# A change to a kernel

A Trainium2 kernel in raw Bass. Each change is traced through the code before it is run; then its result is given, and at the end why.

## The inputs

From the reference program:

~~~python
kernel_name = 'mk_flamingo_gated_d1_seqx_r8_191c3a'
~~~

The reference program's inputs, by name, type and shape:

~~~text
x: float32 [64, 128, 128]
ctx_1024: float32 [64, 77, 128]
g_xattn: float32 [1]
g_ffn: float32 [1]
L0_xattn_wq: float32 [128, 128]
L0_xattn_wk: float32 [128, 128]
L0_xattn_wv: float32 [128, 128]
L0_ffn_Wr: float32 [128, 8]
L0_ffn_br: float32 [8]
L0_ffn_W1: float32 [8, 128, 256]
L0_ffn_b1: float32 [8, 256]
L0_ffn_W2: float32 [8, 256, 128]
L0_ffn_b2: float32 [8, 128]
~~~

## The kernel

This version passes the check below. Parts that the changes do not touch are left out, as marked.

~~~python
from contextlib import ExitStack
import concourse.bass as bass
from concourse import mybir
ALU = mybir.AluOpType
ACT = mybir.ActivationFunctionType
AXIS_X = mybir.AxisListType.X
F32 = mybir.dt.float32
BF16 = mybir.dt.bfloat16
U32 = mybir.dt.uint32
EPS = 1e-5
HEAD_ROWS = 32
ATT_LAG = 2
EXPERT_LAG = 7
def upper(ap):
    return ap.bitcast(BF16).rearrange("p (n t) -> p n t", t=2)[:, :, 1]
def due(count):
    return not isinstance(count, int) or count > 0
def flamingo_kernel(nc, x, ctx_t, g_xattn, g_ffn, w_att_t, w_router, b_router, w1, b1, w2, b2, out):
    B, S, D = x.shape
    GROUPS, _, KEYS4 = ctx_t.shape
    NB = B // GROUPS
    KEYS = KEYS4 // NB
    KEYS_E = KEYS + KEYS % 2
    HEADS, DEPTH = 16, D // 16
    PER = 128 // HEAD_ROWS
    HG = HEADS // PER
    E = w_router.shape[1]
    HID = w1.shape[1] // E
    HC = HID // 128
    TOK = NB * S
    VW = 2 * DEPTH + 1
    SCALE = 1.0 / float(DEPTH) ** 0.5
    assert S == 128 and D == 128 and PER * HG == HEADS and E == 2 * NB
    SLOTS = B + EXPERT_LAG + 1
    BODY = 2 * NB
    FIRST = EXPERT_LAG + NB + 1
    LAST = B - NB
    assert (LAST - FIRST) % BODY == 0
    with ExitStack() as stack:
        def sb(name, shape, dt=F32):
            return stack.enter_context(nc.sbuf_tensor(name, shape, dt))
        def sem(name):
            return stack.enter_context(nc.semaphore(name))
# ... lines 44 to 64 left out
        expert_no = sb("expert_no", [128, NB, E])
        x_in = [sb(f"x_in{i}", [128, NB, D]) for i in range(2)]
        ctx_in = [sb(f"ctx_in{i}", [128, NB, KEYS]) for i in range(2)]
        mean_var = sb("mean_var", [128, 2, 2])
        var_eps = sb("var_eps", [128, 2])
        rstd = sb("rstd", [128, 2])
        shift = sb("shift", [128, 2])
        stats1 = sb("stats1", [128, 6])
        xn1 = sb("xn1", [128, D])
        xT1 = sb("xT1", [128, S])
        q_rows = [sb(f"q_rows{i}", [128, HEADS, HEAD_ROWS], BF16) for i in range(2)]
        k_rows = sb("k_rows", [KEYS_E, HEADS, HEAD_ROWS], BF16)
        v_cols = [sb(f"v_cols{i}", [KEYS, HEADS, VW], BF16) for i in range(4)]
        qT = [sb(f"qT{i}", [128, HG, S], BF16) for i in range(2)]
        qmT = sb("qmT", [128, HG, S], BF16)
        kT = [sb(f"kT{i}", [128, HG, PER, KEYS], BF16) for i in range(2)]
        neg_max = sb("neg_max", [128, HEADS])
        probs = [sb(f"probs{i}", [KEYS, PER * S]) for i in range(HG)]
        probs_lo = [sb(f"probs_lo{i}", [KEYS, PER * S], BF16) for i in range(HG)]
        o_sum = sb("o_sum", [128, HEADS, DEPTH])
        o_rden = sb("o_rden", [128, HEADS])
        o_norm = sb("o_norm", [128, HEADS, DEPTH])
        x1 = [sb(f"x1_{i}", [128, NB, D]) for i in range(2)]
        stats2 = sb("stats2", [128, 6])
        xn2 = sb("xn2", [128, D])
        xT2 = [sb(f"xT2_{i}", [128, TOK]) for i in range(2)]
        xT2_rest = [sb(f"xT2_rest{i}", [128, TOK]) for i in range(2)]
        xT2_mid = [sb(f"xT2_mid{i}", [128, TOK], BF16) for i in range(2)]
        xT2_lo = sb("xT2_lo", [128, TOK], BF16)
        logits0 = sb("logits0", [128, NB, E])
        logits = sb("logits", [128, NB, E])
        top8 = sb("top8", [128, NB, 8])
# ... lines 97 to 111 left out
        def bank(name):
            return stack.enter_context(nc.psum_tensor(name, [128, 512], F32))
# ... lines 114 to 116 left out
        y_bank = bank("y")
        o_bank = bank("o")
        bank_a = bank("bank_a")
        bank_b = bank("bank_b")
        W_LOADS = 6
        s_wa = sem("attention_weights_loaded")
# ... lines 123 to 129 left out
        s_zero = sem("k_rows_cleared")
        s_fill = sem("constants_made")
        s_wlo = sem("weights_lo_made")
        s_b2 = sem("b2_split_step")
        s_rstd = sem("rstd_made")
        s_place = sem("gates_placing_step")
        s_gates = sem("gates_made")
        s_mclr = sem("max_rows_cleared")
        s_xlo = sem("xT2_lo_made")
        s_wr = sem("wr_split_step")
        s_st1, s_mv1 = sem("stats1_made"), sem("mean_var1_made")
        s_ve, s_shift = sem("var_eps_made"), sem("shift_made")
        s_qlo, s_klo, s_vlo = sem("q_lo_made"), sem("k_lo_made"), sem("v_lo_made")
        s_kTd = sem("kT_made_by_dve")
        s_max = sem("max_made")
        s_mlo = sem("max_parts_made")
        s_plo = [sem(f"probs_lo_made{h}") for h in range(HG)]
        s_osum, s_orden, s_onorm, s_x1 = sem("o_sum_made"), sem("o_rden_made"), sem("o_norm_made"), sem("x1_made")
        s_st2, s_mv2 = sem("stats2_made"), sem("mean_var2_made")
        s_xrest = sem("xT2_rest_made")
        s_logit0 = sem("logits_summed")
        s_route = sem("routing_step")
        s_gate = sem("gate_step")
        s_acc = sem("expert_added")
        s_tanh = sem("tanh_made")
        s_xn1, s_xn2 = sem("xn1_made"), sem("xn2_made")
        s_xT1 = sem("xT1_made")
        s_qhi, s_khi, s_vhi = sem("q_hi_made"), sem("k_hi_made"), sem("v_hi_made")
        s_qT, s_qmT = sem("qT_made"), sem("qmT_made")
        s_kT = sem("kT_made")
        s_exp = sem("exp_made")
        s_relu = sem("hidden_made")
        s_xT2, s_xmid = sem("xT2_made"), sem("xT2_mid_made")
        s_gexp = sem("gap_exp_made")
        p_xT1, p_q, p_kv, p_qT, p_kT = (sem("pe_" + n) for n in ("xT1", "q", "kv", "qT", "kT"))
        p_max, p_qmT, p_st, p_pv = (sem("pe_" + n) for n in ("max_scores", "qmT", "scores", "values"))
        p_f1, p_f2 = sem("pe_hidden"), sem("pe_expert")
        p_xT2, p_rt = sem("pe_xT2"), sem("pe_router")
        KT_BY_ACT = 2
        ROUTE = 7
        router_out = slice(PER * KEYS, PER * KEYS + NB * 3 * E)
        FILLS_Q0, FILLS_KV, FILLS = 1, 7, 12
        def kt_view(rows):
            return bank_b[:].bitcast(BF16)[rows, 0:HG * 80].rearrange("p (h k) -> p h k", h=HG)[:, :, 0:KEYS]
        def slots(eng, slot):
            for s in range(FIRST):
                slot(s, s, 0)
            with eng.Fori(0, (LAST - FIRST) // BODY) as it:
                for n in range(FIRST, FIRST + BODY):
                    slot(it * BODY + n, n, it)
            for s in range(LAST, SLOTS):
                slot(s, s, 0)
        def active(s, lag):
            return not isinstance(s, int) or 0 <= s - lag < B
        def group_of(n, it, lag):
            return it * (BODY // NB) + (n - lag) // NB
        def group_at(s, n, it, lag):
            if (n - lag) % NB != 0 or not active(s, lag):
                return None
            return group_of(n, it, lag)
        block = stack.enter_context(nc.Block())
        @block.sync
        def _(sp):
            x_g = x.rearrange("(g i) s d -> g s i d", i=NB)
            out_g = out.rearrange("(g i) s d -> g s i d", i=NB)
            ctx_g = ctx_t.rearrange("g d (i k) -> g d i k", i=NB)
            def load(g, par):
                if due(NB * (g - 1)):
                    sp.wait_ge(s_x1, NB * (g - 1))
                sp.dma_start(x_in[par][:], x_g[g]).then_inc(s_x[par], 16)
                if due(NB * (g - 1)):
                    sp.wait_ge(p_kv, NB * (g - 1))
                sp.dma_start(ctx_in[par][:], ctx_g[g]).then_inc(s_ctx[par], 16)
            def store(g):
                sp.wait_ge(s_acc, E * (g + 1))
                sp.dma_start(out_g[g], result[:]).then_inc(s_out, 16)
            load(0, 0)
            sp.dma_start(w_att[:], w_att_t).then_inc(s_wa, 16)
            load(1, 1)
            sp.dma_start(w1_sb[:], w1).then_inc(s_w, 16)
            sp.dma_start(w2_sb[:], w2).then_inc(s_w, 16)
            load(2, 0)
            load(3, 1)
            store(0)
            with sp.Fori(4, GROUPS - 1, 2) as g0:
                load(g0, 0)
                store(g0 - 3)
                load(g0 + 1, 1)
                store(g0 - 2)
            for g in range(GROUPS - 3, GROUPS):
                store(g)
            sp.wait_ge(s_out, 16 * GROUPS)
        @block.tensor
        def _(pe):
            mm = nc.tensor.matmul
            def x1_transpose(b):
                if due(b - 1):
                    pe.wait_ge(s_qmT, b - 1)
                elif due(b):
                    pe.wait_ge(s_qT, b)
                pe.wait_ge(s_xn1, b + 1)
                nc.tensor.transpose(bank_a[:, 0:S], xn1[:], ident[:]).then_inc(p_xT1, 1)
            def project_q(b):
                pe.wait_ge(s_xT1, b + 1)
                mm(bank_a[:, 0:D], xT1[:], wq_sb, start=True, stop=True).then_inc(p_q, 1)
            def project_kv(b, n, it):
                pe.wait_ge(s_ctx[(n // NB) % 2], 16 * (it + n // BODY + 1))
                if due(b):
                    pe.wait_ge(s_kT, b)
                    pe.wait_ge(s_kTd, b)
                mm(bank_b[0:KEYS, 0:2 * D], ctx_in[(n // NB) % 2][:, n % NB, :], wkv_sb,
                   start=True, stop=True).then_inc(p_kv, 1)
            def transpose_q(b, n):
                pe.wait_ge(s_qlo, b + 1)
                if due(b - 1):
                    pe.wait_ge(s_mclr, b - 1)
                view = bank_a[:].bitcast(BF16)
                for h in range(HG):
                    last = nc.tensor.transpose(view[:, h * S:(h + 1) * S],
                                               q_rows[n % 2][:, h * PER:(h + 1) * PER, :], ident_b[:])
                last.then_inc(p_qT, 1)
            def x2_transpose(b, kv_done):
                pe.wait_ge(s_xn2, b + 1)
                if kv_done is not None:
                    pe.wait_ge(s_klo, kv_done)
                    pe.wait_ge(s_vlo, kv_done)
                elif due(b):
                    pe.wait_ge(s_xT2, b)
                    pe.wait_ge(s_kT, B)
                    pe.wait_ge(s_kTd, B)
                nc.tensor.transpose(bank_b[:, 0:S], xn2[:], ident[:]).then_inc(p_xT2, 1)
            def transpose_k(b):
                pe.wait_ge(s_klo, b + 1)
                pe.wait_ge(s_vlo, b + 1)
                if due(b - ATT_LAG):
                    pe.wait_ge(s_xT2, b - ATT_LAG)
                view = bank_b[:].bitcast(BF16)
                for h in range(HG):
                    last = nc.tensor.transpose(view[:, h * 80:h * 80 + KEYS_E],
                                               k_rows[:, h * PER:(h + 1) * PER, :],
                                               ident_b[0:KEYS_E, 0:KEYS_E])
                last.then_inc(p_kT, 1)
            def max_scores(b, n, h):
                pe.wait_ge(s_qT, b + 1)
                pe.wait_ge(s_kT, b + 1)
                pe.wait_ge(s_kTd, b + 1)
                if due(HG * b + h):
                    pe.wait_ge(s_max, HG * b + h)
                mm(max_bank[:, 0:PER * KEYS], qT[n % 2][:, h, :],
                   kT[n % 2][:, h, :, :], start=True, stop=True).then_inc(p_max, 1)
            def transpose_qm(b, n):
                pe.wait_ge(s_mlo, 2 * (b + 1))
                pe.wait_ge(s_qT, min(b + 2, B) if isinstance(b, int) else b + 2)
                view = bank_a[:].bitcast(BF16)
                for h in range(HG):
                    last = nc.tensor.transpose(view[:, h * S:(h + 1) * S],
                                               q_rows[n % 2][:, h * PER:(h + 1) * PER, :], ident_b[:])
                last.then_inc(p_qmT, 1)
            def scores(b, n, h):
                pe.wait_ge(s_qmT, b + 1)
                if due(HG * b + h):
                    pe.wait_ge(s_exp, HG * b + h)
                for j in range(PER):
                    last = mm(score_bank[0:KEYS, j * S:(j + 1) * S], kT[n % 2][:, h, j, :],
                              qmT[:, h, :], start=(j == 0), stop=True, skip_group_check=True)
                last.then_inc(p_st, 1)
            def values(b, n, h):
                if h == 0:
                    if due(b):
                        pe.wait_ge(s_osum, b)
                    if due(b):
                        pe.wait_ge(s_orden, b)
                pe.wait_ge(s_plo[h], b + 1)
                hi = upper(probs[h][:])
                for j in range(PER):
                    head = h * PER + j
                    o = o_bank[:, head * VW:(head + 1) * VW]
                    v = v_cols[n % 4][:, head, :]
                    mm(o, hi[:, j * S:(j + 1) * S], v, start=(head == 0), stop=False,
                       skip_group_check=True)
                    last = mm(o, probs_lo[h][:, j * S:(j + 1) * S], v, start=False, stop=True,
                              skip_group_check=True)
                last.then_inc(p_pv, 1)
            def route(g, s, par):
                pe.wait_ge(s_xlo, NB * (g + 1))
                pe.wait_ge(s_xmid, NB * (g + 1))
                pe.wait_ge(s_wr, 6)
                if active(s, 1):
                    pe.wait_ge(s_max, HG * (s - 1) + 1)
                else:
                    pe.wait_ge(s_max, HG * B)
                if due(g):
                    pe.wait_ge(s_logit0, g)
                pe.wait_ge(s_xT2, NB * (g + 1))
                hi = upper(xT2[par][:])
                for i in range(NB):
                    cut = slice(i * S, (i + 1) * S)
                    o = max_bank[:, router_out][:, i * 3 * E:(i + 1) * 3 * E]
                    mm(o, hi[:, cut], wr3[:], start=(i == 0), stop=False, skip_group_check=True)
                    mm(o, xT2_mid[par][:, cut], wr3[:], start=False, stop=False, skip_group_check=True)
                    last = mm(o, xT2_lo[:, cut], wr3[:], start=False, stop=True, skip_group_check=True)
                last.then_inc(p_rt, 1)
            def hidden_part(t, m, par, g):
                if m == 0:
# ... lines 334 to 339 left out
                o = hidden_bank[m % 2][:]
                w_hi = upper(w1_sb[:])
                mm(o, w_hi[:, cut], upper(xT2[par][:]), start=True, stop=False)
                mm(o, w1_lo[:, cut], upper(xT2[par][:]), start=False, stop=False)
                if m == 0:
                    pe.wait_ge(s_xmid, NB * (g + 1))
                mm(o, w_hi[:, cut], xT2_mid[par][:], start=False, stop=True).then_inc(p_f1, 1)
            def expert_out(e, m, tokens):
                if tokens[0] == 0:
# ... lines 349 to 351 left out
                    if isinstance(e, int) and e == 0:
                        pe.wait_ge(s_b2, 5)
                        pe.wait_ge(s_fill, FILLS)
                    bias = b2_split[:, None, m * D:(m + 1) * D].to_broadcast([96, NB, D])
                    mm(y_bank[:], ones_b[:], bias, start=True, stop=False, skip_group_check=True)
                for i in tokens:
                    cut = slice(i * S, (i + 1) * S)
                    for c in range(HC):
                        k = (HC * m + c) % 4
                        w = slice((HC * m + c) * D, (HC * m + c + 1) * D)
                        last = mm(y_bank[:, cut], hidden[k][:, cut], w2_sb[:, w], start=False,
                                  stop=(c == HC - 1), skip_group_check=True)
                if tokens[-1] == NB - 1:
                    last.then_inc(p_f2, 1)
            def slot(s, n, it):
                a, b, c = active(s, 0), active(s, 1), active(s, ATT_LAG)
# ... lines 368 to 374 left out
                def h_part(k):
                    if f:
                        hidden_part(4 * u + k, 2 * m0 + k, par, group_of(n, it, EXPERT_LAG))
                def y_part(which, tokens):
                    if (prev if which < 0 else f):
                        expert_out(2 * u + which, (m0 + which) % E, tokens)
# ... lines 381 to 431 left out
        def _(act):
            copy = nc.scalar.copy
            def exp_scores(b, n, h):
                act.wait_ge(p_st, HG * b + h + 1)
                if due(HG * (b - 1) + h + 1):
                    act.wait_ge(p_pv, HG * (b - 1) + h + 1)
                nc.scalar.activation(probs[h][:], score_bank[0:KEYS, 0:PER * S], ACT.Exp,
                                     scale=SCALE).then_inc(s_exp, 1)
            def norm(xn, x_rows, col, made, s):
                act.wait_ge(s_shift, s + 2)
                nc.scalar.activation(xn[:], x_rows, ACT.Identity, bias=shift[:, col:col + 1],
                                     scale=rstd[:, col:col + 1]).then_inc(made, 1)
            def norm1(s, n):
                if due(s + 1):
                    act.wait_ge(p_xT1, s + 1)
                norm(xn1, x_in[((n + 1) // NB) % 2][:, (n + 1) % NB, :], 0, s_xn1, s)
            def norm2(s, x_par, x_i):
                if due(s - 3):
                    act.wait_ge(p_xT2, s - 3)
                norm(xn2, x1[x_par][:, x_i, :], 1, s_xn2, s)
            def relu(u, m0, k):
                t, e, m = 4 * u + k, 2 * u + k // HC, m0 + k
                act.wait_ge(p_f1, t + 1)
                if due(e - 1):
                    act.wait_ge(p_f2, e - 1)
                nc.scalar.activation(hidden[m % 4][:], hidden_bank[m % 2][:], ACT.Relu,
                                     bias=b1_sb[:, m:m + 1]).then_inc(s_relu, 1)
            def slot(s, n, it):
# ... lines 460 to 466 left out
                if n == 4:
                    act.wait_ge(s_b2, 2)
                    act.wait_ge(s_fill, FILLS)
                    copy(b2_split[0:1, :], upper(b2_rows[0:1, :])).then_inc(s_b2, 1)
                    copy(b2_split[32:33, :], upper(b2_rest[32:33, :])).then_inc(s_b2, 1)
                    copy(b2_split[64:65, :], b2_rest2[64:65, :]).then_inc(s_b2, 1)
                if f:
                    relu(u, m0, 0)
                if a:
                    act.wait_ge(p_xT1, s + 1)
                    if due(s):
                        act.wait_ge(p_q, s)
                    copy(xT1[:], bank_a[:, 0:S]).then_inc(s_xT1, 1)
                if f:
                    relu(u, m0, 1)
                if c:
                    exp_scores(s - 2, n, 0)
                if a:
# ... lines 485 to 487 left out
                    if n == 0:
                        act.wait_ge(s_fill, FILLS_Q0)
                    if n == 1:
                        act.wait_ge(s_fill, FILLS)
                    q = bank_a[:, 0:D].rearrange("p (h d) -> p h d", h=HEADS)
                    copy(q_rows[n % 2][:, :, 0:2 * DEPTH].rearrange("p h (t d) -> p h t d", t=2),
                         q.unsqueeze(2).to_broadcast([128, HEADS, 2, DEPTH])).then_inc(s_qhi, 1)
                if c:
                    exp_scores(s - 2, n, 1)
                if a:
                    act.wait_ge(p_kv, s + 1)
                    if due(s):
                        act.wait_ge(p_kT, s)
                    if n == 0:
                        act.wait_ge(s_fill, FILLS_KV)
                    k = bank_b[0:KEYS, 0:D].rearrange("p (h d) -> p h d", h=HEADS)
                    k_out = k_rows[0:KEYS, :, 0:4 * DEPTH].rearrange("p h (t d) -> p h t d", t=4)
                    copy(k_out[:, :, 0:4:2, :][:, :, 0:2, :],
                         k.unsqueeze(2).to_broadcast([KEYS, HEADS, 2, DEPTH])).then_inc(s_khi, 1)
                    if due(HG * (s - 3)):
                        act.wait_ge(p_pv, HG * (s - 3))
                    v = bank_b[0:KEYS, D:2 * D].rearrange("p (h d) -> p h d", h=HEADS)
                    copy(v_cols[n % 4][:, :, 0:DEPTH], v).then_inc(s_vhi, 1)
                if c:
                    exp_scores(s - 2, n, 2)
                if f:
                    relu(u, m0, 2)
                if c:
                    exp_scores(s - 2, n, 3)
                if o:
                    norm2(s, x_par, x_i)
                if f:
                    relu(u, m0, 3)
                if gr is not None:
                    act.wait_ge(s_route, ROUTE * gr + 3)
                    nc.scalar.activation(gap_exp[:], top_gap[:], ACT.Exp).then_inc(s_gexp, 1)
                if a:
                    act.wait_ge(p_qT, s + 1)
                    if due(HG * (s - 1)):
                        act.wait_ge(p_max, HG * (s - 1))
                    copy(qT[n % 2][:].rearrange("p h s -> p (h s)"),
                         bank_a[:].bitcast(BF16)[:, 0:HG * S]).then_inc(s_qT, 1)
                if o:
                    act.wait_ge(p_xT2, s - 2)
                    copy(xT2[x_par][:, x_i * S:(x_i + 1) * S], bank_b[:, 0:S]).then_inc(s_xT2, 1)
                if active(s + 1, 0):
                    norm1(s, n)
                if active(s, 1):
                    act.wait_ge(p_qmT, s)
                    if due(HG * (s - 1)):
                        act.wait_ge(p_st, HG * (s - 1))
                    copy(qmT[:].rearrange("p h s -> p (h s)"),
                         bank_a[:].bitcast(BF16)[:, 0:HG * S]).then_inc(s_qmT, 1)
                if a:
# ... lines 542 to 544 left out
                    for j in range(KT_BY_ACT):
                        r = slice(HEAD_ROWS * j, HEAD_ROWS * (j + 1))
                        last = copy(kT[n % 2][r, :, j, :], kt_view(r))
                    last.then_inc(s_kT, 1)
                if o:
                    act.wait_ge(s_xrest, s - 2)
                    copy(xT2_mid[x_par][:, x_i * S:(x_i + 1) * S],
                         xT2_rest[x_par][:, x_i * S:(x_i + 1) * S]).then_inc(s_xmid, 1)
            act.dma_start(gates_in[:, 0:1], g_xattn.partition_broadcast(128)).then_inc(s_gin, 16)
# ... lines 554 to 563 left out
        def _(dve):
            V = nc.vector
            def norm1_stats(b, n, loads):
                dve.wait_ge(s_x[(n // NB) % 2], 16 * loads)
                if due(b):
                    dve.wait_ge(s_mv1, b)
                V.bn_stats(stats1[:], x_in[(n // NB) % 2][:, n % NB, :]).then_inc(s_st1, 1)
            def norm_columns(s):
                return slice(0 if active(s + 1, 0) else 1, 2 if active(s, ATT_LAG + 1) else 1)
            def norm_var(s):
                if active(s + 1, 0):
                    dve.wait_ge(s_mv1, s + 2)
                if active(s, ATT_LAG + 1):
                    dve.wait_ge(s_mv2, s - ATT_LAG)
                if due(s + 1):
                    dve.wait_ge(s_rstd, s + 1)
                cols = norm_columns(s)
                V.tensor_scalar_add(var_eps[:, cols], mean_var[:, cols, 1], EPS).then_inc(s_ve, 1)
            def norm_shift(s):
                dve.wait_ge(s_rstd, s + 2)
                cols = norm_columns(s)
                V.scalar_tensor_tensor(out=shift[:, cols], in0=mean_var[:, cols, 0], scalar=-1.0,
                                       in1=rstd[:, cols], op0=ALU.mult, op1=ALU.mult).then_inc(s_shift, 1)
            def head_max(b, h):
                dve.wait_ge(p_max, HG * b + h + 1)
                if h == 0:
                    if due(b):
                        dve.wait_ge(s_mlo, 2 * b)
                V.tensor_reduce(neg_max[:, h * PER:(h + 1) * PER],
                                max_bank[:, 0:PER * KEYS].rearrange("p (j k) -> p j k", j=PER),
                                AXIS_X, ALU.max, negate=True).then_inc(s_max, 1)
            def add_expert(e, m, par, g):
                dve.wait_ge(p_f2, e + 1)
# ... lines 597 to 604 left out
                for i in range(NB):
                    last = V.scalar_tensor_tensor(
                        out=dst[:, i, :], in0=y_bank[:, i * D:(i + 1) * D], scalar=gates[par][:, i, m:m + 1],
                        in1=src[:, i, :], op0=ALU.mult, op1=ALU.add)
                last.then_inc(s_acc, 1)
            def logits_sum(g, s):
                r0 = ROUTE * g
                dve.wait_ge(p_rt, g + 1)
                if active(s, 1):
                    dve.wait_ge(p_max, HG * (s - 1) + 2)
                if due(r0):
                    dve.wait_ge(s_route, r0)
                V.tensor_reduce(logits0[:], max_bank[:, router_out].rearrange(
                    "p (i t e) -> p i e t", i=NB, t=3), AXIS_X, ALU.add).then_inc(s_logit0, 1)
            def logits_bias(g):
                dve.wait_ge(s_logit0, g + 1)
                if due(g):
                    dve.wait_ge(s_gates, g)
                V.tensor_tensor(logits[:], logits0[:], br_sb[:, None, :].to_broadcast([128, NB, E]),
                                ALU.add).then_inc(s_route, 1)
            def route_max(g):
                for i in range(NB):
                    last = V.max(top8[:, i, :], logits[:, i, :])
                last.then_inc(s_route, 1)
            def route_gap(g):
                dve.wait_ge(s_route, ROUTE * g + 2)
                if due(g):
                    dve.wait_ge(s_gexp, g)
                V.tensor_tensor(top_gap[:], top8[:, :, 1], top8[:, :, 0],
                                ALU.subtract).then_inc(s_route, 1)
            def route_index(g):
                for i in range(NB):
                    last = V.max_index(top8_at[:, i, :], top8[:, i, :], logits[:, i, :])
                last.then_inc(s_route, 1)
            def route_masks(g):
                dve.wait_ge(s_route, ROUTE * g + 5)
                V.tensor_tensor(first[:], expert_no[:], top8_at[:, :, 0:1].to_broadcast([128, NB, E]),
                                ALU.is_equal)
                V.tensor_tensor(second[:], expert_no[:], top8_at[:, :, 1:2].to_broadcast([128, NB, E]),
                                ALU.is_equal).then_inc(s_route, 1)
            def gate_sum(g):
                dve.wait_ge(s_gexp, g + 1)
                V.tensor_scalar_add(gap_one[:], gap_exp[:], 1.0).then_inc(s_route, 1)
            def gate_inverse(g):
                dve.wait_ge(s_route, ROUTE * g + 4)
                V.reciprocal(gap_inv[:], gap_one[:]).then_inc(s_route, 1)
            def gate_first(g):
                dve.wait_ge(s_route, ROUTE * g + 6)
                dve.wait_ge(s_tanh, 1)
                V.tensor_scalar(gate1[:], gap_inv[:], tanh_g[:, 1:2], None, ALU.mult).then_inc(s_gate, 1)
            def gate_second(g):
                dve.wait_ge(s_gate, 2 * g + 1)
                V.tensor_tensor(gate2[:], gate1[:], gap_exp[:], ALU.mult).then_inc(s_gate, 1)
            def split_experts(part):
                half = slice(part * (E * HID // 2), (part + 1) * (E * HID // 2))
                if part == 0:
                    dve.wait_ge(s_w, 16 * W_LOADS)
                V.tensor_tensor(w1_lo[:, half], w1_sb[:, half], upper(w1_sb[:])[:, half], ALU.subtract).then_inc(s_wlo, 1)
            def split_router():
                dve.wait_ge(s_w, 16 * W_LOADS)
                V.tensor_tensor(wr_rest[:], wr_sb[:], upper(wr_sb[:]), ALU.subtract).then_inc(s_wr, 1)
                V.tensor_copy(wr3[:, 0, :], upper(wr_sb[:])).then_inc(s_wr, 1)
                dve.wait_ge(s_wr, 2)
                V.tensor_tensor(wr_rest2[:], wr_rest[:], upper(wr_rest[:]), ALU.subtract).then_inc(s_wr, 1)
                V.tensor_copy(wr3[:, 1, :], upper(wr_rest[:])).then_inc(s_wr, 1)
                dve.wait_ge(s_wr, 4)
                V.tensor_copy(wr3[:, 2, :], wr_rest2[:]).then_inc(s_wr, 2)
            def slot(s, n, it):
# ... lines 673 to 679 left out
                o = active(s, ATT_LAG + 1)
                ob, on = s - ATT_LAG - 1, n - ATT_LAG - 1
                o_par = (on // NB) % 2
                if 3 <= n < 5:
                    split_experts(n - 3)
                if n == 4:
                    split_router()
                if n == 0:
                    dve.wait_ge(s_fill, FILLS)
                if loop or 1 <= u <= B:
                    add_expert(2 * u - 2, (m0 - 2) % E, ((n - 1 - EXPERT_LAG) // NB) % 2,
                               group_of(n, it, EXPERT_LAG + 1))
                if o:
                    dve.wait_ge(p_pv, HG * (ob + 1))
                    if due(ob):
                        dve.wait_ge(s_onorm, ob)
                    heads = o_bank[:, 0:HEADS * VW].rearrange("p (h v) -> p h v", h=HEADS)
                    V.tensor_reduce(o_sum[:], heads[:, :, 0:2 * DEPTH].rearrange("p h (t d) -> p h d t", t=2),
                                    AXIS_X, ALU.add).then_inc(s_osum, 1)
                    V.reciprocal(o_rden[:], heads[:, :, 2 * DEPTH]).then_inc(s_orden, 1)
                ahead = loop or s + 1 < B
                if ahead:
                    norm1_stats(s + 1, n + 1, it + (n + 1) // BODY + 1)
                if o:
                    dve.wait_ge(s_osum, ob + 1)
                    dve.wait_ge(s_orden, ob + 1)
                    if due(ob):
                        dve.wait_ge(s_x1, ob)
                    V.tensor_tensor(o_norm[:], o_sum[:], o_rden[:].unsqueeze(2).to_broadcast(
                        [128, HEADS, DEPTH]), ALU.mult).then_inc(s_onorm, 1)
                if b:
                    head_max(s - 1, 0)
                if o:
                    dve.wait_ge(s_onorm, ob + 1)
                    dve.wait_ge(s_tanh, 1)
                    if on % NB == 0:
                        if due(E * group_of(n, it, ATT_LAG + 1) - 2 * E + 1):
                            dve.wait_ge(s_acc, E * group_of(n, it, ATT_LAG + 1) - 2 * E + 1)
                    V.scalar_tensor_tensor(out=x1[o_par][:, on % NB, :],
                                           in0=o_norm[:].rearrange("p h d -> p (h d)"),
                                           scalar=tanh_g[:, 0:1], in1=x_in[o_par][:, on % NB, :],
                                           op0=ALU.mult, op1=ALU.add).then_inc(s_x1, 1)
                if o:
                    dve.wait_ge(s_x1, ob + 1)
                    if due(ob):
                        dve.wait_ge(s_mv2, ob)
                    V.bn_stats(stats2[:], x1[o_par][:, on % NB, :]).then_inc(s_st2, 1)
                if gr is not None:
# ... lines 728 to 735 left out
                if o:
                    dve.wait_ge(s_st2, ob + 1)
                if (ahead or o) and due(s + 1):
                    dve.wait_ge(s_shift, s + 1)
                if a:
                    dve.wait_ge(s_qhi, s + 1)
                    V.tensor_tensor(q_rows[n % 2][:, :, 2 * DEPTH:3 * DEPTH],
                                    bank_a[:, 0:D].rearrange("p (h d) -> p h d", h=HEADS),
                                    q_rows[n % 2][:, :, 0:DEPTH], ALU.subtract).then_inc(s_qlo, 1)
                if ahead:
                    V.bn_aggr(mean_var[:, 0, :], stats1[:]).then_inc(s_mv1, 1)
# ... lines 747 to 753 left out
                    route_max(gr)
                if (ahead or o) and gr is not None:
                    norm_shift(s)
                if loop or 1 <= u <= B:
                    add_expert(2 * u - 1, (m0 - 1) % E, ((n - 1 - EXPERT_LAG) // NB) % 2,
                               group_of(n, it, EXPERT_LAG + 1))
                if gr is not None:
                    route_gap(gr)
                if (ahead or o) and gr is None:
                    norm_shift(s)
                if a:
                    dve.wait_ge(s_khi, s + 1)
                    dve.wait_ge(s_vhi, s + 1)
                    V.tensor_tensor(k_rows[0:KEYS, :, DEPTH:2 * DEPTH],
                                    bank_b[0:KEYS, 0:D].rearrange("p (h d) -> p h d", h=HEADS),
                                    k_rows[0:KEYS, :, 0:DEPTH], ALU.subtract).then_inc(s_klo, 1)
                if a:
                    V.tensor_tensor(v_cols[n % 4][:, :, DEPTH:2 * DEPTH],
                                    bank_b[0:KEYS, D:2 * D].rearrange("p (h d) -> p h d", h=HEADS),
                                    v_cols[n % 4][:, :, 0:DEPTH], ALU.subtract).then_inc(s_vlo, 1)
                bb, q = s - 1, q_rows[(n - 1) % 2]
                if b:
                    head_max(s - 1, 3)
                if b:
                    dve.wait_ge(s_max, HG * (bb + 1))
                    V.tensor_copy(q[:, :, 3 * DEPTH], upper(neg_max[:])).then_inc(s_mlo, 1)
                    V.tensor_tensor(q[:, :, 3 * DEPTH + 1], neg_max[:], upper(neg_max[:]),
                                    ALU.subtract).then_inc(s_mlo, 1)
                if gr is not None:
                    gate_sum(gr)
                    route_index(gr)
                    gate_inverse(gr)
# ... lines 786 to 788 left out
                if o:
                    cols = slice((on % NB) * S, (on % NB + 1) * S)
                    dve.wait_ge(s_xT2, ob + 1)
                    V.tensor_tensor(xT2_rest[o_par][:, cols], xT2[o_par][:, cols],
                                    upper(xT2[o_par][:])[:, cols], ALU.subtract).then_inc(s_xrest, 1)
                if a:
                    dve.wait_ge(p_kT, s + 1)
                    if due(HG * (s - 1)):
                        dve.wait_ge(p_st, HG * (s - 1))
                    for j in range(KT_BY_ACT, PER):
                        r = slice(HEAD_ROWS * j, HEAD_ROWS * (j + 1))
                        last = V.tensor_copy(kT[n % 2][r, :, j, :], kt_view(r))
                    last.then_inc(s_kTd, 1)
            norm1_stats(0, 0, 1)
            dve.wait_ge(s_st1, 1)
            V.bn_aggr(mean_var[:, 0, :], stats1[:]).then_inc(s_mv1, 1)
            norm_var(-1)
            norm_shift(-1)
            slots(dve, slot)
        @block.gpsimd
        def _(pool):
            G = nc.gpsimd
            def probs_low(b, h):
                pool.wait_ge(s_exp, HG * b + h + 1)
                if due(HG * (b - 1) + h + 1):
                    pool.wait_ge(p_pv, HG * (b - 1) + h + 1)
                G.tensor_tensor(probs_lo[h][:], probs[h][:], upper(probs[h][:]),
                                ALU.subtract).then_inc(s_plo[h], 1)
            def slot(s, n, it):
                c, f = active(s, ATT_LAG), active(s, EXPERT_LAG)
                u = s - EXPERT_LAG
                m0 = 2 * ((n - EXPERT_LAG) % NB)
                x_par, x_i = ((n - 4) // NB) % 2, (n - 4) % NB
                gr = group_at(s, n, it, EXPERT_LAG)
                if n == 2:
                    split_b2()
                if n == 3:
                    split_b2_again()
                if c and due(s - 1):
                    pool.wait_ge(p_qmT, s - 1)
                if active(s, ATT_LAG + 2):
                    pool.wait_ge(s_xmid, s - 3)
                    if x_i == 0:
                        if due(group_of(n, it, ATT_LAG + 2)):
                            pool.wait_ge(p_rt, group_of(n, it, ATT_LAG + 2))
                    cut = slice(x_i * S, (x_i + 1) * S)
                    G.tensor_tensor(xT2_lo[:, cut], xT2_rest[x_par][:, cut], xT2_mid[x_par][:, cut],
                                    ALU.subtract).then_inc(s_xlo, 1)
                if c:
                    G.memset(q_rows[n % 2][:, :, 3 * DEPTH:3 * DEPTH + 2], 0.0).then_inc(s_mclr, 1)
                    probs_low(s - 2, 0)
                norm_rstd(s)
                if c:
                    probs_low(s - 2, 1)
                    probs_low(s - 2, 2)
                    probs_low(s - 2, 3)
                if gr is not None:
                    place_gates(gr, (n - EXPERT_LAG) // NB % 2)
            def place_gates(g, par):
                pool.wait_ge(s_route, ROUTE * g + 7)
                pool.wait_ge(s_gate, 2 * g + 2)
                G.tensor_tensor(first_g[:], first[:], gate1[:].unsqueeze(2).to_broadcast([128, NB, E]),
                                ALU.mult).then_inc(s_place, 1)
                G.tensor_tensor(second_g[:], second[:], gate2[:].unsqueeze(2).to_broadcast([128, NB, E]),
                                ALU.mult).then_inc(s_place, 1)
                pool.wait_ge(s_place, 2 * (g + 1))
                if due(g - 1):
                    pool.wait_ge(s_acc, E * (g - 1))
                G.tensor_tensor(gates[par][:], first_g[:], second_g[:], ALU.add).then_inc(s_gates, 1)
            def split_b2():
                pool.wait_ge(s_w, 16 * W_LOADS)
                G.tensor_tensor(b2_rest[:], b2_rows[:], upper(b2_rows[:]), ALU.subtract).then_inc(s_b2, 1)
            def split_b2_again():
                pool.wait_ge(s_b2, 1)
                G.tensor_tensor(b2_rest2[:], b2_rest[:], upper(b2_rest[:]), ALU.subtract).then_inc(s_b2, 1)
            def norm_rstd(s):
                if active(s + 1, 0) or active(s, ATT_LAG + 1):
                    pool.wait_ge(s_ve, s + 2)
                    if due(s + 1):
                        pool.wait_ge(s_shift, s + 1)
                        pool.wait_ge(s_xn1, min(s + 1, B) if isinstance(s, int) else s + 1)
                    if due(s - ATT_LAG - 1):
                        pool.wait_ge(s_xn2, s - ATT_LAG - 1)
                    cols = slice(0 if active(s + 1, 0) else 1, 2 if active(s, ATT_LAG + 1) else 1)
                    G.tensor_tensor(rstd[:, cols], var_eps[:, cols], power[:, cols], ALU.pow).then_inc(s_rstd, 1)
            G.memset(power[:], -0.5).then_inc(s_power, 1)
            G.memset(ident[:], 0.0).then_inc(s_ident0, 1)
            G.memset(ident_b[:], 0.0).then_inc(s_ident0, 1)
            pool.wait_ge(s_ident0, 2)
            for t in (ident, ident_b):
                G.affine_select(out=t[:], in_=t[:], compare_op=ALU.not_equal, fill=1.0, base=0,
                                pattern=[[-1, 128]], channel_multiplier=1).then_inc(s_ident, 1)
            pool.wait_ge(s_power, 1)
            norm_rstd(-1)
            G.memset(q_rows[0][:], 0.0).then_inc(s_fill, 1)
            G.memset(k_rows[:], 0.0).then_inc(s_zero, 1)
            pool.wait_ge(s_zero, 1)
            G.memset(k_rows[:, :, 3 * DEPTH:3 * DEPTH + 2], 1.0).then_inc(s_fill, 1)
            for t in v_cols:
                G.memset(t[:, :, 2 * DEPTH:VW], 1.0).then_inc(s_fill, 1)
            for t in (kT[0], q_rows[1], kT[1]):
                G.memset(t[:], 0.0).then_inc(s_fill, 1)
            G.memset(ones_b[:], 1.0).then_inc(s_fill, 1)
            G.iota(expert_no[:], pattern=[[0, NB], [1, E]], base=0, channel_multiplier=0,
                   allow_small_or_imprecise_dtypes=True).then_inc(s_fill, 1)
            G.memset(b2_split[:], 0.0).then_inc(s_fill, 1)
            slots(pool, slot)
def kernel(x, ctx_1024, g_xattn, g_ffn, L0_xattn_wq, L0_xattn_wk, L0_xattn_wv, L0_ffn_Wr, L0_ffn_br,
           L0_ffn_W1, L0_ffn_b1, L0_ffn_W2, L0_ffn_b2):
    import numpy as np
    import concourse.bacc as bacc
    from concourse.bass_utils import run_bass_kernel_spmd
    x = np.asarray(x)
    ctx = np.asarray(ctx_1024)
    B, K, D = ctx.shape
    E, _, H = np.asarray(L0_ffn_W1).shape
# ... lines 905 to 916 left out
    arrays = {k: np.ascontiguousarray(v) for k, v in arrays.items()}
    nc = bacc.Bacc("TRN2", target_bir_lowering=False, num_devices=1)
    aps = [nc.dram_tensor(k, v.shape, mybir.dt.from_np(v.dtype), kind="ExternalInput").ap()
           for k, v in arrays.items()]
    out = nc.dram_tensor("out", x.shape, F32, kind="ExternalOutput").ap()
# ... lines 922 to 925 left out
~~~

## The check

Each version is built for the chip and then run in the instruction-level simulator with its race detector on. The run must end, and the outputs must be finite and agree with the reference within bounds. A version can fail by a data race, a semaphore race, a deadlock, NaN or inf, wrong values, a read of memory that it has not written, or a refusal by the build. The simulator fills memory that was never written with NaN and refuses most reads of bytes that still belong to an earlier tile. The race detector takes semaphore waits and drains, with what follows from them, as order. Queue order serves between TensorE's matmuls and transposes, except in the row-tile case below; on another engine it does not order a compute instruction's write after an earlier compute instruction's read, whatever the distance. It also counts as data races, when nothing orders them, two engines on one PSUM bank and 32-partition quadrant, reads included; two matmuls from different row tiles of one tiling mode into one bank and quadrant; and two Pool instructions in which different Q7 cores both read or both write the same 16 partitions, the cores being counted from each operand's start partition. A wait on an engine's compute instruction covers its earlier compute instructions. Most reads of SBUF or PSUM bytes last written under another tensor's name are refused, padding included.

## Change 1, to the kernel above

~~~diff
--- before.py
+++ after.py
@@ -28,7 +28,7 @@
     HID = w1.shape[1] // E
     HC = HID // 128
     TOK = NB * S
-    VW = 2 * DEPTH + 1
+    VW = DEPTH + 1
     SCALE = 1.0 / float(DEPTH) ** 0.5
     assert S == 128 and D == 128 and PER * HG == HEADS and E == 2 * NB
     SLOTS = B + EXPERT_LAG + 1
@@ -74,14 +74,12 @@
         xT1 = sb("xT1", [128, S])
         q_rows = [sb(f"q_rows{i}", [128, HEADS, HEAD_ROWS], BF16) for i in range(2)]
         k_rows = sb("k_rows", [KEYS_E, HEADS, HEAD_ROWS], BF16)
-        v_cols = [sb(f"v_cols{i}", [KEYS, HEADS, VW], BF16) for i in range(4)]
+        v_cols = [sb(f"v_cols{i}", [KEYS, HEADS, VW]) for i in range(4)]
         qT = [sb(f"qT{i}", [128, HG, S], BF16) for i in range(2)]
         qmT = sb("qmT", [128, HG, S], BF16)
         kT = [sb(f"kT{i}", [128, HG, PER, KEYS], BF16) for i in range(2)]
         neg_max = sb("neg_max", [128, HEADS])
         probs = [sb(f"probs{i}", [KEYS, PER * S]) for i in range(HG)]
-        probs_lo = [sb(f"probs_lo{i}", [KEYS, PER * S], BF16) for i in range(HG)]
-        o_sum = sb("o_sum", [128, HEADS, DEPTH])
         o_rden = sb("o_rden", [128, HEADS])
         o_norm = sb("o_norm", [128, HEADS, DEPTH])
         x1 = [sb(f"x1_{i}", [128, NB, D]) for i in range(2)]
@@ -139,12 +137,11 @@
         s_wr = sem("wr_split_step")
         s_st1, s_mv1 = sem("stats1_made"), sem("mean_var1_made")
         s_ve, s_shift = sem("var_eps_made"), sem("shift_made")
-        s_qlo, s_klo, s_vlo = sem("q_lo_made"), sem("k_lo_made"), sem("v_lo_made")
+        s_qlo, s_klo = sem("q_lo_made"), sem("k_lo_made")
         s_kTd = sem("kT_made_by_dve")
         s_max = sem("max_made")
         s_mlo = sem("max_parts_made")
-        s_plo = [sem(f"probs_lo_made{h}") for h in range(HG)]
-        s_osum, s_orden, s_onorm, s_x1 = sem("o_sum_made"), sem("o_rden_made"), sem("o_norm_made"), sem("x1_made")
+        s_orden, s_onorm, s_x1 = sem("o_rden_made"), sem("o_norm_made"), sem("x1_made")
         s_st2, s_mv2 = sem("stats2_made"), sem("mean_var2_made")
         s_xrest = sem("xT2_rest_made")
         s_logit0 = sem("logits_summed")
@@ -154,7 +151,7 @@
         s_tanh = sem("tanh_made")
         s_xn1, s_xn2 = sem("xn1_made"), sem("xn2_made")
         s_xT1 = sem("xT1_made")
-        s_qhi, s_khi, s_vhi = sem("q_hi_made"), sem("k_hi_made"), sem("v_hi_made")
+        s_qhi, s_khi, s_v = sem("q_hi_made"), sem("k_hi_made"), sem("v_made")
         s_qT, s_qmT = sem("qT_made"), sem("qmT_made")
         s_kT = sem("kT_made")
         s_exp = sem("exp_made")
@@ -252,7 +249,7 @@
                 pe.wait_ge(s_xn2, b + 1)
                 if kv_done is not None:
                     pe.wait_ge(s_klo, kv_done)
-                    pe.wait_ge(s_vlo, kv_done)
+                    pe.wait_ge(s_v, kv_done)
                 elif due(b):
                     pe.wait_ge(s_xT2, b)
                     pe.wait_ge(s_kT, B)
@@ -260,7 +257,7 @@
                 nc.tensor.transpose(bank_b[:, 0:S], xn2[:], ident[:]).then_inc(p_xT2, 1)
             def transpose_k(b):
                 pe.wait_ge(s_klo, b + 1)
-                pe.wait_ge(s_vlo, b + 1)
+                pe.wait_ge(s_v, b + 1)
                 if due(b - ATT_LAG):
                     pe.wait_ge(s_xT2, b - ATT_LAG)
                 view = bank_b[:].bitcast(BF16)
@@ -296,19 +293,12 @@
             def values(b, n, h):
                 if h == 0:
                     if due(b):
-                        pe.wait_ge(s_osum, b)
-                    if due(b):
-                        pe.wait_ge(s_orden, b)
-                pe.wait_ge(s_plo[h], b + 1)
-                hi = upper(probs[h][:])
+                        pe.wait_ge(s_onorm, b)
+                pe.wait_ge(s_exp, HG * b + h + 1)
                 for j in range(PER):
                     head = h * PER + j
-                    o = o_bank[:, head * VW:(head + 1) * VW]
-                    v = v_cols[n % 4][:, head, :]
-                    mm(o, hi[:, j * S:(j + 1) * S], v, start=(head == 0), stop=False,
-                       skip_group_check=True)
-                    last = mm(o, probs_lo[h][:, j * S:(j + 1) * S], v, start=False, stop=True,
-                              skip_group_check=True)
+                    last = mm(o_bank[:, head * VW:(head + 1) * VW], probs[h][:, j * S:(j + 1) * S],
+                              v_cols[n % 4][:, head, :], start=(head == 0), stop=True, skip_group_check=True)
                 last.then_inc(p_pv, 1)
             def route(g, s, par):
                 pe.wait_ge(s_xlo, NB * (g + 1))
@@ -507,7 +497,7 @@
                     if due(HG * (s - 3)):
                         act.wait_ge(p_pv, HG * (s - 3))
                     v = bank_b[0:KEYS, D:2 * D].rearrange("p (h d) -> p h d", h=HEADS)
-                    copy(v_cols[n % 4][:, :, 0:DEPTH], v).then_inc(s_vhi, 1)
+                    copy(v_cols[n % 4][:, :, 0:DEPTH], v).then_inc(s_v, 1)
                 if c:
                     exp_scores(s - 2, n, 2)
                 if f:
@@ -694,18 +684,15 @@
                     if due(ob):
                         dve.wait_ge(s_onorm, ob)
                     heads = o_bank[:, 0:HEADS * VW].rearrange("p (h v) -> p h v", h=HEADS)
-                    V.tensor_reduce(o_sum[:], heads[:, :, 0:2 * DEPTH].rearrange("p h (t d) -> p h d t", t=2),
-                                    AXIS_X, ALU.add).then_inc(s_osum, 1)
-                    V.reciprocal(o_rden[:], heads[:, :, 2 * DEPTH]).then_inc(s_orden, 1)
+                    V.reciprocal(o_rden[:], heads[:, :, DEPTH]).then_inc(s_orden, 1)
                 ahead = loop or s + 1 < B
                 if ahead:
                     norm1_stats(s + 1, n + 1, it + (n + 1) // BODY + 1)
                 if o:
-                    dve.wait_ge(s_osum, ob + 1)
                     dve.wait_ge(s_orden, ob + 1)
                     if due(ob):
                         dve.wait_ge(s_x1, ob)
-                    V.tensor_tensor(o_norm[:], o_sum[:], o_rden[:].unsqueeze(2).to_broadcast(
+                    V.tensor_tensor(o_norm[:], heads[:, :, 0:DEPTH], o_rden[:].unsqueeze(2).to_broadcast(
                         [128, HEADS, DEPTH]), ALU.mult).then_inc(s_onorm, 1)
                 if b:
                     head_max(s - 1, 0)
@@ -763,14 +750,10 @@
                     norm_shift(s)
                 if a:
                     dve.wait_ge(s_khi, s + 1)
-                    dve.wait_ge(s_vhi, s + 1)
+                    dve.wait_ge(s_v, s + 1)
                     V.tensor_tensor(k_rows[0:KEYS, :, DEPTH:2 * DEPTH],
                                     bank_b[0:KEYS, 0:D].rearrange("p (h d) -> p h d", h=HEADS),
                                     k_rows[0:KEYS, :, 0:DEPTH], ALU.subtract).then_inc(s_klo, 1)
-                if a:
-                    V.tensor_tensor(v_cols[n % 4][:, :, DEPTH:2 * DEPTH],
-                                    bank_b[0:KEYS, D:2 * D].rearrange("p (h d) -> p h d", h=HEADS),
-                                    v_cols[n % 4][:, :, 0:DEPTH], ALU.subtract).then_inc(s_vlo, 1)
                 bb, q = s - 1, q_rows[(n - 1) % 2]
                 if b:
                     head_max(s - 1, 3)
@@ -808,12 +791,6 @@
         @block.gpsimd
         def _(pool):
             G = nc.gpsimd
-            def probs_low(b, h):
-                pool.wait_ge(s_exp, HG * b + h + 1)
-                if due(HG * (b - 1) + h + 1):
-                    pool.wait_ge(p_pv, HG * (b - 1) + h + 1)
-                G.tensor_tensor(probs_lo[h][:], probs[h][:], upper(probs[h][:]),
-                                ALU.subtract).then_inc(s_plo[h], 1)
             def slot(s, n, it):
                 c, f = active(s, ATT_LAG), active(s, EXPERT_LAG)
                 u = s - EXPERT_LAG
@@ -836,12 +813,7 @@
                                     ALU.subtract).then_inc(s_xlo, 1)
                 if c:
                     G.memset(q_rows[n % 2][:, :, 3 * DEPTH:3 * DEPTH + 2], 0.0).then_inc(s_mclr, 1)
-                    probs_low(s - 2, 0)
                 norm_rstd(s)
-                if c:
-                    probs_low(s - 2, 1)
-                    probs_low(s - 2, 2)
-                    probs_low(s - 2, 3)
                 if gr is not None:
                     place_gates(gr, (n - EXPERT_LAG) // NB % 2)
             def place_gates(g, par):
@@ -885,7 +857,7 @@
             pool.wait_ge(s_zero, 1)
             G.memset(k_rows[:, :, 3 * DEPTH:3 * DEPTH + 2], 1.0).then_inc(s_fill, 1)
             for t in v_cols:
-                G.memset(t[:, :, 2 * DEPTH:VW], 1.0).then_inc(s_fill, 1)
+                G.memset(t[:, :, DEPTH:VW], 1.0).then_inc(s_fill, 1)
             for t in (kT[0], q_rows[1], kT[1]):
                 G.memset(t[:], 0.0).then_inc(s_fill, 1)
             G.memset(ones_b[:], 1.0).then_inc(s_fill, 1)
~~~

### Trace

1. The diff, hunk by hunk.
- `VW` goes from `2 * DEPTH + 1` = 17 to `DEPTH + 1` = 9 (D = 128, DEPTH = 8): shape of `v_cols`, column layout of `o_bank`.
- `v_cols` becomes F32; `probs_lo` and `o_sum` go.
- Semaphores `s_vlo`, `s_plo`, `s_osum` go; `s_vhi` is renamed `s_v`.
- `x2_transpose`, `transpose_k`: wait on `s_v` in place of `s_vlo` (`bank_b`).
- `values`: one fp32 matmul per head from `probs[h]` and `v_cols`; waits are `s_onorm >= b` and `s_exp >= HG*b+h+1`.
- ACT's copy of v increments `s_v`.
- DVE: the reduce into `o_sum` goes; the reciprocal reads `heads[:, :, DEPTH]`; `o_norm` reads `heads[:, :, 0:DEPTH]` from `o_bank`.
- DVE: the `k_rows` subtract waits `s_v`; the `v_cols` low subtract goes.
- Pool: `probs_low` and its four calls go, with waits on `s_exp` and `p_pv`.
- Pool: the ones column is `t[:, :, DEPTH:VW]`.

2. Shapes and legality. Head 15 writes `o_bank[:, 135:144]`, inside 512 columns. Both matmul operands are F32 in SBUF on partitions 0..KEYS-1, the same kind as `mm(bank_a[:, 0:D], xT1[:], wq_sb, ...)` with F32 `xT1`; `probs[h]` as lhsT is [KEYS, 128], giving 128 output partitions. The moving size is 9, an odd count in fp32; the Trainium skill does not say that this is refused. The `o_norm` multiply has one PSUM tensor input and one SBUF input (`o_rden`), within the limit of one PSUM input in the Trainium skill, page "PSUM — Partial Sum Buffer". Each `v_cols` tile goes from 16·17·2 = 544 to 16·9·4 = 576 bytes, while four `probs_lo` tiles of 1 KiB leave.

3. Written bits. `start=(head == 0)` clears the bits of the whole bank on all four quadrants. Heads 1..15 write disjoint columns with clear bits and overwrite. Each head has one matmul, so nothing adds onto stale data. Columns 0..143 are all written before DVE reads them.

4. `v_cols` writers. Pool writes column 8 once (1.0), ACT writes columns 0..7 after `act.wait_ge(s_fill, FILLS_KV)` at n = 0; the four memsets are fills 3 to 6, below 7, and the count of fills is still 12. Is the ACT copy for batch b ordered before `values(b)`? `exp_scores(b, ...)` runs on ACT in slot b+2, the copy in slot b, and `values` waits on `s_exp`; a wait on the later ACT instruction covers the earlier. Reuse: slot s overwrites the tile of batch s-4 after `act.wait_ge(p_pv, HG * (s - 3))`; at s = 4 that is 4, all of batch 0. Closed.

5. `o_bank`. DVE reads batch ob after `p_pv >= 4(ob+1)`. The last reader is now the `o_norm` multiply, which increments `s_onorm` to ob+1. `values(b, h=0)` waits `s_onorm >= b`: b = 1 needs 1 (batch 0 read), b = 9 needs 9, the last b = B-1 needs B-1. The multiply comes after the reciprocal and waits `s_orden`, so both readers are covered. Can it cycle? Between the two sits `norm1_stats(s + 1)`, which waits on `s_x`, whose load waits `s_x1 >= NB*(g-1)` and `p_kv`, both from batches a group back. These do not depend on `values(ob+1)`, so no cycle appears in the printed lines.

6. `probs[h]`. `exp_scores(b, h)` writes after `p_pv >= HG*(b-1)+h+1`, PE's read for batch b-1; PE is now the only reader. PE reads after `s_exp >= 4b+h+1`: b = 0, h = 0 gives 1; b = 5, h = 3 gives 24. Ordered both ways.

7. `bank_b`. Readers of the k/v projection: ACT k copy, ACT v copy, DVE subtract. DVE waits `s_khi` and `s_v`, so the two engines never overlap. `transpose_k` and `x2_transpose` wait `s_klo` and `s_v`, which cover all three.

8. Waits lost on PE. `s_plo[h] >= b+1` placed `values(b)` after Pool's slot b+2 work, among it the `xT2_lo` subtract, the `q_rows` memset and, for h ≥ 1, `norm_rstd`. PE's use of `q_rows` has its own `pe.wait_ge(s_mclr, b - 1)` in `transpose_q`, and PE does not read `rstd`. ACT gained Pool order through `p_pv`: its write of `q_rows` columns 0..15 does not meet the memset's columns 24..25, and `norm` waits `s_shift`, which follows `s_rstd`.

9. Waits lost on Pool. `probs_low(s-2, h)` put Pool after ACT's exp in slot s and after `values(s-3)`. Remaining Pool work, apart from `split_b2` and `split_b2_again`:
- `xT2_lo`: waits `s_xmid >= s-3` and, at `x_i == 0`, `p_rt`. Own waits.
- The memset of `q_rows[n % 2]` columns 24..25: waits `p_qmT >= s-1`, the last PE read of batch s-2; `transpose_qm` waited `s_mlo`, so DVE's writes of those columns are covered. The next DVE write, for batch s, follows `s_max`, `p_max`, `s_qT`, `p_qT`, and `transpose_q(s)` waited `s_mclr >= s-1`.
- `norm_rstd`: waits `s_ve`, `s_shift`, `s_xn1`, `s_xn2`. Do they cover ACT's reads of `rstd`? Column 0 was last read by `norm1(s-1)`, count s+1, matching. Column 1 was last read by `norm2(s-1)`, batch s-4, count s-3 = `s - ATT_LAG - 1`, matching.
- `place_gates`: own waits on `s_route`, `s_gate`, `s_place`, `s_acc`.

10. Pool neighbours. With `probs_low` gone, the memset and `norm_rstd` are adjacent, then `place_gates` or the next slot. The Trainium skill, page "GPSIMD Engine Reference", warns that consecutive Pool instructions are no barrier between cores. All these operands start at partition 0, so each core keeps its own 16 partitions. Same-tensor reuse on Pool: `rstd` rewrite follows `s_shift >= s+1`, which follows the earlier `s_rstd`; `first_g` rewrite for g follows `s_route`, after `logits_bias` waited `s_gates >= g`; `xT2_lo` slices are rewritten a group later after `p_rt`. The second memset of one `q_rows` follows `p_qmT`, which follows `transpose_q` and its `s_mclr` wait.

11. DVE order that others took from `s_vlo`. The removed subtract came directly after the one that increments `s_klo`, and both PE functions still wait `s_klo`, so the covered DVE history is the same. Order taken from `s_osum` and `s_orden` is widened by `s_onorm`.

12. Left-out lines: the PE, ACT and DVE `slot` bodies, `add_expert`, `expert_out` and `hidden_part` are partly unseen, and the position of `values` in PE's slot is not printed.

13. Values. fp32 probs times fp32 v replaces the two-part bf16 product; column 8 gives the denominator. Accuracy does not fall.

14. Weighing. No certain fault was found. The riskiest new access is the `o_norm` multiply reading `o_bank` later than before, against the next `values`; `pe.wait_ge(s_onorm, b)` closes it. Remaining risks, in order: a build refusal of the 9-column fp32 matmul, an order lost with `probs_low` in unseen lines, a cycle in the unseen PE slot. The version is expected to pass.

Verdict before the run: it passes the check (chance of passing: 80 in 100).

### Result

The version passed the check. It also gave the right result on a Trainium2 chip.

## Why change 1 passed

A near version failed with a data race:

~~~text
PsumBankConflict: PSUM bank conflict (core 0): DVE READ(bank_b) and the earlier Activation READ(bank_b) both use PSUM bank 7, partitions 0-31, and nothing orders them: the earlier instruction is Activation instruction #12 and engine DVE is only synchronized with Activation instructions through #11.
Prior Instruction I-3799 : ACT TensorCopy out=[dt.float32@v_cols0_set:[[144, 77], [9, 16], [1, 8]]] in=[dt.float32@bank_b_set+128:[[512, 77], [1, 128]]]  update:S[v_made]++1
[cut]
~~~

From that version to this one:

~~~diff
--- before.py
+++ after.py
@@ -751,4 +751,5 @@
                 if a:
                     dve.wait_ge(s_khi, s + 1)
+                    dve.wait_ge(s_v, s + 1)
                     V.tensor_tensor(k_rows[0:KEYS, :, DEPTH:2 * DEPTH],
                                     bank_b[0:KEYS, 0:D].rearrange("p (h d) -> p h d", h=HEADS),
~~~

The change most easily breaks at `bank_b`, where it removes the `v_cols` low subtract and renames `s_vhi` to `s_v`. Three instructions still read the k/v projection: ACT's k copy (`s_khi`), ACT's v copy (`s_v`) and DVE's `k_rows` subtract. The reads touch different columns, `0:D` for DVE and `D:2 * D` for the v copy, and the subtract needs no v data, so `dve.wait_ge(s_v, s + 1)` looks removable. It is not. The Trainium skill, page "PSUM — Partial Sum Buffer", states that two engines on one bank and 32-partition quadrant collide, read against read and at disjoint columns included.

The near version lacks that one wait. Its message names the pair: a DVE read of `bank_b`, likely the subtract, against ACT's copy into `v_cols0` from offset 128, I-3799, which increments `v_made`. DVE is synchronized through Activation instruction #11, likely the k copy met by `s_khi`, and the v copy is #12. Message and page agree. In the passing kernel `dve.wait_ge(s_vhi, s + 1)` stood at the same place and gave this protection; the change keeps it under the new name.

The other exposed place, the later read of `o_bank` by the `o_norm` multiply, is held by `pe.wait_ge(s_onorm, b)`; a version without it was not run.

The trace in hindsight. Step 7 decided it: DVE waits on both `s_khi` and `s_v` before reading `bank_b`, the line the near version lacks. Step 14 ranked the `o_bank` read as riskiest; the fault that a run shows lies in `bank_b`. The result settles the three doubts of step 14: the 9-column fp32 matmul builds and gives right values on the chip, the race detector found no order lost with `probs_low`, and the run ended. Steps 5 and 8 rested partly on the left-out PE `slot`, step 2 on the unprinted dtype of `wq_sb`.

To carry over. When a change removes an engine's use of data from a PSUM bank, check whether the wait that went with it also kept two engines' reads of that bank and quadrant apart. Such a wait stays needed when both accesses are reads of disjoint columns.
